# First full version of a post-LN transformer layer (per-token head attention, NF4-quantised SwiGLU FFN) with hand-placed semaphores across all five engines

A Trainium2 kernel in raw Bass, reviewed for correctness before it was run.

## The reference

~~~python
import numpy as np
import jax
import jax.numpy as jnp
def _softmax(x, axis=-1):
    return jax.nn.softmax(x, axis=axis)
def _gelu(x):
    return jax.nn.gelu(x, approximate=True)
def _silu(x):
    return jax.nn.silu(x)
def _sigmoid(x):
    return jax.nn.sigmoid(x)
def _layernorm(x, axis=-1, eps=1e-05):
    m = jnp.mean(x, axis=axis, keepdims=True)
    v = jnp.var(x, axis=axis, keepdims=True)
    return (x - m) / jnp.sqrt(v + eps)
def _scatter_add(tgt, idx, src, axis=0):
    return tgt.at[idx].add(src)
def _segment_sum(src, seg, n):
    return jax.ops.segment_sum(src, seg, n)
kernel_name = 'mk_seq_postln_d1_jaxref_r8_f42381'
def setup_inputs(seed: int=0):
    np.random.seed(seed)
    _w = jnp.asarray
    def _L0_attn_setup():
        import jax, jax.numpy as jnp
        import numpy as np
        HIDDEN = 512
        NUM_HEADS = 32
        HEAD_DIM = HIDDEN // NUM_HEADS
        def _fp8_roundtrip(x):
            return x.astype(jnp.float8_e4m3fn).astype(jnp.float32)
        key = jax.random.key(seed)
        ks = jax.random.split(key, 10)
        B, S = (2, 512)
        hidden_states = jax.random.normal(ks[0], (B, S, HIDDEN), dtype=jnp.float32)
        scale = 0.02
        def lin(kw, kb):
            w = jax.random.normal(kw, (HIDDEN, HIDDEN), dtype=jnp.float32) * scale
            b = jax.random.normal(kb, (HIDDEN,), dtype=jnp.float32) * scale
            return (w, b)
        wq, bq = lin(ks[1], ks[2])
        wk, bk = lin(ks[3], ks[4])
        wv, bv = lin(ks[5], ks[6])
        wl, bl = lin(ks[7], ks[8])
        wq, bq = (_fp8_roundtrip(wq), _fp8_roundtrip(bq))
        wk, bk = (_fp8_roundtrip(wk), _fp8_roundtrip(bk))
        wv, bv = (_fp8_roundtrip(wv), _fp8_roundtrip(bv))
        return {'hidden_states': hidden_states, 'wq': wq, 'bq': bq, 'wk': wk, 'bk': bk, 'wv': wv, 'bv': bv, 'wl': wl, 'bl': bl}
    _L0_attn_in = _L0_attn_setup()
    def _L0_ffn_setup():
        import jax, jax.numpy as jnp
        import numpy as np
        NF4_CODE = jnp.array([-1.0, -0.6961928009986877, -0.5250730514526367, -0.39491748809814453, -0.28444138169288635, -0.18477343022823334, -0.09105003625154495, 0.0, 0.07958029955625534, 0.16093020141124725, 0.24611230194568634, 0.33791524171829224, 0.44070982933044434, 0.5626170039176941, 0.7229568362236023, 1.0], dtype=jnp.float32)
        BLOCKSIZE = 64
        def nf4_quant_dequant(w):
            shape = w.shape
            flat = w.reshape(-1, BLOCKSIZE)
            absmax = jnp.max(jnp.abs(flat), axis=1, keepdims=True)
            normalized = flat / jnp.where(absmax == 0, 1.0, absmax)
            bounds = (NF4_CODE[:-1] + NF4_CODE[1:]) * 0.5
            idx = jnp.searchsorted(bounds, normalized)
            return (NF4_CODE[idx] * absmax).reshape(shape)
        key = jax.random.key(seed)
        k1, k2, k3, kx = jax.random.split(key, 4)
        D, H = (512, 1376)
        scale = 0.02
        w1 = jax.random.normal(k1, (H, D), jnp.float32) * scale
        w2 = jax.random.normal(k2, (H, D), jnp.float32) * scale
        w3 = jax.random.normal(k3, (D, H), jnp.float32) * scale
        x = jax.random.normal(kx, (2, 256, D), jnp.float32)
        return {'x': x, 'w1': w1, 'w2': w2, 'w3': w3}
    _L0_ffn_in = _L0_ffn_setup()
    _d = {'L0_attn_hidden_states': _L0_attn_in['hidden_states'], 'L0_attn_wq': _L0_attn_in['wq'], 'L0_attn_bq': _L0_attn_in['bq'], 'L0_attn_wk': _L0_attn_in['wk'], 'L0_attn_bk': _L0_attn_in['bk'], 'L0_attn_wv': _L0_attn_in['wv'], 'L0_attn_bv': _L0_attn_in['bv'], 'L0_attn_wl': _L0_attn_in['wl'], 'L0_attn_bl': _L0_attn_in['bl'], 'L0_ffn_w1': _L0_ffn_in['w1'], 'L0_ffn_w2': _L0_ffn_in['w2'], 'L0_ffn_w3': _L0_ffn_in['w3']}
    _x0 = _d['L0_attn_hidden_states']
    _d['L0_attn_hidden_states'] = jax.random.normal(jax.random.fold_in(jax.random.key(seed), 1), (4, 512, 512), dtype=_x0.dtype)
    del _x0
    return _d
def reference(L0_attn_hidden_states, L0_attn_wq, L0_attn_bq, L0_attn_wk, L0_attn_bk, L0_attn_wv, L0_attn_bv, L0_attn_wl, L0_attn_bl, L0_ffn_w1, L0_ffn_w2, L0_ffn_w3):
    def _L0_attn_ref(hidden_states, wq, bq, wk, bk, wv, bv, wl, bl):
        import jax, jax.numpy as jnp
        import numpy as np
        HIDDEN = 512
        NUM_HEADS = 32
        HEAD_DIM = HIDDEN // NUM_HEADS
        def _fp8_roundtrip(x):
            return x.astype(jnp.float8_e4m3fn).astype(jnp.float32)
        B, S, E = hidden_states.shape
        H, D = (NUM_HEADS, HEAD_DIM)
        q = (hidden_states @ wq.T + bq).reshape(B, S, H, D)
        k = (hidden_states @ wk.T + bk).reshape(B, S, H, D)
        v = (hidden_states @ wv.T + bv).reshape(B, S, H, D)
        latent = hidden_states @ wl.T + bl
        scores = jnp.einsum('bshd,bstd->bsht', q, k) / np.sqrt(D).astype(np.float32)
        probs = jax.nn.softmax(scores, axis=-1)
        context = jnp.einsum('bsht,bstd->bshd', probs, v).reshape(B, S, E)
        return context
    def _L0_ffn_ref(x, w1, w2, w3):
        import jax, jax.numpy as jnp
        import numpy as np
        NF4_CODE = jnp.array([-1.0, -0.6961928009986877, -0.5250730514526367, -0.39491748809814453, -0.28444138169288635, -0.18477343022823334, -0.09105003625154495, 0.0, 0.07958029955625534, 0.16093020141124725, 0.24611230194568634, 0.33791524171829224, 0.44070982933044434, 0.5626170039176941, 0.7229568362236023, 1.0], dtype=jnp.float32)
        BLOCKSIZE = 64
        def nf4_quant_dequant(w):
            shape = w.shape
            flat = w.reshape(-1, BLOCKSIZE)
            absmax = jnp.max(jnp.abs(flat), axis=1, keepdims=True)
            normalized = flat / jnp.where(absmax == 0, 1.0, absmax)
            bounds = (NF4_CODE[:-1] + NF4_CODE[1:]) * 0.5
            idx = jnp.searchsorted(bounds, normalized)
            return (NF4_CODE[idx] * absmax).reshape(shape)
        dq1 = nf4_quant_dequant(w1)
        dq2 = nf4_quant_dequant(w2)
        dq3 = nf4_quant_dequant(w3)
        gate = jnp.einsum('bsd,hd->bsh', x, dq1)
        up = jnp.einsum('bsd,hd->bsh', x, dq2)
        h = jax.nn.silu(gate) * up
        return jnp.einsum('bsh,dh->bsd', h, dq3)
    x = L0_attn_hidden_states
    x = _layernorm(x + _L0_attn_ref(x, L0_attn_wq, L0_attn_bq, L0_attn_wk, L0_attn_bk, L0_attn_wv, L0_attn_bv, L0_attn_wl, L0_attn_bl), axis=-1)
    x = _layernorm(x + _L0_ffn_ref(x, L0_ffn_w1, L0_ffn_w2, L0_ffn_w3), axis=-1)
    return x
_drawn_inputs = setup_inputs
def setup_inputs(seed=0):
    import zlib
    import numpy as np
    out = dict(_drawn_inputs(seed))
    spreads = {}
    factors = {'L0_attn_wq': 3.195,
     'L0_attn_bq': 8.0,
     'L0_attn_wk': 2.993,
     'L0_attn_bk': 8.0,
     'L0_attn_bv': 8.0}
    for name, (base, spread) in spreads.items():
        noise = np.random.default_rng([zlib.crc32(name.encode()), seed]).standard_normal(out[name].shape)
        drawn = base * np.exp(spread * noise) if base else spread * noise
        out[name] = jnp.asarray(drawn.astype(out[name].dtype))
    for name, factor in factors.items():
        out[name] = (out[name] * factor).astype(out[name].dtype)
    return out
~~~

## The kernel

A first version; none has passed the check yet.

The kernel runs the layer in two phases over eight blocks of 256 tokens. Phase 1 pipelines projection, attention across heads and the first layer norm over consecutive trips, and fits the NF4 quantise-dequantise of the three FFN weights into the gaps. Phase 2 reuses the phase 1 SBUF for the split FFN weights, then runs gate/up, SiLU, down and the second layer norm. Precision is kept with high/low float32r pairs and a three-part bf16 split of q and k, and layouts are changed by storing to internal DRAM and reloading.

~~~python
from contextlib import ExitStack
import numpy as np
import concourse.bass as bass
from concourse import mybir
F32 = mybir.dt.float32
F32R = mybir.dt.float32r
BF16 = mybir.dt.bfloat16
ALU = mybir.AluOpType
ACT = mybir.ActivationFunctionType
AX = mybir.AxisListType
P = 128
NF4 = np.array([-1.0, -0.6961928009986877, -0.5250730514526367, -0.39491748809814453,
                -0.28444138169288635, -0.18477343022823334, -0.09105003625154495, 0.0,
                0.07958029955625534, 0.16093020141124725, 0.24611230194568634,
                0.33791524171829224, 0.44070982933044434, 0.5626170039176941,
                0.7229568362236023, 1.0], dtype=np.float32)
BOUNDS = (NF4[:-1] + NF4[1:]) * np.float32(0.5)
LEVELS = len(BOUNDS)
QBLOCK = 64
EPS = 1e-5
TINY = 1.2e-38
STEEP = float(2.0 ** 64)
def level_bound(i):
    b = BOUNDS[i]
    return float(b if NF4[i + 1] > 0 else np.nextafter(b, np.float32(2.0), dtype=np.float32))
def layer_kernel(nc, x, wq, bq, wk, bk, wv, bv, w1, w2, w3, out):
    B, S, E = x.shape
    T = B * S
    KC = E // P
    H, D = 32, 16
    HID = w1.shape[0]
    NJ = -(-HID // P)
    HLAST = HID - (NJ - 1) * P
    TB = 256
    NB = T // TB
    NT = TB // P
    Q4 = 4
    TI = TB // Q4
    GI = 16
    NG = TI // GI
    Q_TERMS = [0, 0, 0, 1, 1, 2]
    K_TERMS = [0, 1, 2, 0, 1, 0]
    KS = D * len(Q_TERMS)
    QB = HID * E // (P * QBLOCK)
    QN = -(-QB // NB)
    QF = QN * QBLOCK
    QLAP = QN * NB - QB
    N_CONST = 3
    NY = 3
    xf = x.rearrange("b s e -> (b s) e")
    of = out.rearrange("b s e -> (b s) e")
    weights = [w1, w2, w3]
    qk_d = nc.dram_tensor("qk_parts", [2, 3, E, T], BF16, kind="Internal").ap()
    v_d = nc.dram_tensor("v_feature_major", [E, T], F32, kind="Internal").ap()
    xT_d = nc.dram_tensor("x_feature_major", [E, T], F32, kind="Internal").ap()
    ctx_d = nc.dram_tensor("context_feature_major", [E, T], F32, kind="Internal").ap()
    x1_d = nc.dram_tensor("x1_feature_major", [E, T], F32, kind="Internal").ap()
    dq_d = nc.dram_tensor("dequantised", [3, HID * E], F32, kind="Internal").ap()
    def features(t, t0, n=TB):
        return t.rearrange("(c p) t -> p c t", p=P)[:, :, bass.ds(t0, n)]
    with ExitStack() as both, ExitStack() as first:
        def sb(name, shape, dt, stack=first):
            return stack.enter_context(nc.sbuf_tensor(name, shape, dt))
        def sem(name):
            return both.enter_context(nc.semaphore(name))
        def bank(name, n):
            return both.enter_context(nc.psum_tensor(name, [P, n, 512], F32))
        ident = sb("ident", [P, P], F32, both)
        ident_r = sb("ident_r", [P, P], F32R, both)
        mean_w = sb("mean_w", [P, P], F32, both)
        half_neg = sb("half_neg", [P, TB], F32, both)
        bound_b = sb("bound_b", [P, LEVELS], F32, both)
        w_h = sb("w_h", [P, 3, KC, E], F32R)
        w_l = sb("w_l", [P, 3, KC, E], F32R)
        bias = sb("bias", [P, 3, KC], F32)
        x_tok = sb("x_tok", [P, NT, E], F32)
        xT = sb("xT", [P, KC, TB], F32)
        x_h = sb("x_h", [P, KC, TB], F32R)
        x_l = sb("x_l", [P, KC, TB], F32R)
        qk = sb("qk", [P, 2, KC, TB], F32)
        qk_part = sb("qk_part", [P, 2, 3, KC * TB], BF16)
        vT = sb("vT", [P, KC, TB], F32)
        q_st = sb("q_st", [KS, H, TB], BF16)
        k_st = sb("k_st", [KS, H, TB], BF16)
        v_bd = sb("v_bd", [P, Q4, D, TI], F32)
        prob2 = sb("prob2", [P, 2, TI, H], F32)
        prob, probT = prob2[:, 0], prob2[:, 1]
        smax = sb("smax", [P, TI], F32)
        ssum = sb("ssum", [P, TI], F32)
        srec = sb("srec", [P, TI], F32)
        ctx = sb("ctx", [Q4 * D, H, TI], F32)
        y1 = sb("y1", [P, KC, TB], F32)
        ctxT = sb("ctxT", [P, KC, TB], F32)
        sq1 = sb("sq1", [P, KC, TB], F32)
        ve1 = sb("ve1", [P, TB], F32)
        rstd1 = sb("rstd1", [P, TB], F32)
        nf_w = sb("nf_w", [P, 3, QF], F32)
        nf_acc = sb("nf_acc", [P, 3, QF], F32)
        nf_y = sb("nf_y", [P, NY, QF], F32)
        nf_max = sb("nf_max", [P, 3, QN], F32)
        nf_den = sb("nf_den", [P, 3, QN], F32)
        nf_rec = sb("nf_rec", [P, 3, QN], F32)
        wst = prob2[:].rearrange("p a i h -> p a (i h)").rearrange("p a (m e) -> p a m e", e=E)
        first.close()
        second = both
        f1_h = sb("f1_h", [P, 2, KC, NJ * P], F32R, second)
        f1_l = sb("f1_l", [P, 2, KC, NJ * P], F32R, second)
        f3_h = sb("f3_h", [P, NJ, E], F32R, second)
        f3_l = sb("f3_l", [P, NJ, E], F32R, second)
        NS = 2
        stg = sb("stg", [P, NS + 1, KC, P], F32, second)
        x1 = sb("x1", [P, KC, TB], F32, second)
        x1_h = sb("x1_h", [P, KC, TB], F32R, second)
        x1_l = sb("x1_l", [P, KC, TB], F32R, second)
        silu = sb("silu", [P, 2, TB], F32, second)
        hid = sb("hid", [P, 2, TB], F32, second)
        hid_h = sb("hid_h", [P, NJ, TB], F32R, second)
        hid_l = sb("hid_l", [P, NJ, TB], F32R, second)
        st6 = sb("st6", [P, 2, 6], F32, second)
        mv = sb("mv", [P, 2, 2], F32, second)
        ve2 = sb("ve2", [P, 2], F32, second)
        rstd2 = sb("rstd2", [P, 2], F32, second)
        nmr2 = sb("nmr2", [P, 2], F32, second)
        o_tok = sb("o_tok", [P, 2, E], F32, second)
        ps_t = bank("ps_t", 2)
        ps_a = bank("ps_a", 2)
        ps_s = bank("ps_s", 2)
        ps_c = bank("ps_c", 2)
        s_const = sem("s_const")
        s_identr = sem("s_identr")
        s_bias = sem("s_bias")
        s_wload = [sem(f"s_wload{i}") for i in range(3)]
        s_wtr = sem("s_wtr")
        s_wh = sem("s_wh")
        s_wl = sem("s_wl")
        s_x = sem("s_x")
        s_xtr = sem("s_xtr")
        s_xT = sem("s_xT")
        s_xh = sem("s_xh")
        s_xl = sem("s_xl")
        s_proj = sem("s_proj")
        s_evac = sem("s_evac")
        s_part_h = sem("s_part_h")
        s_part_r = sem("s_part_r")
        s_part_m = sem("s_part_m")
        s_part_l = sem("s_part_l")
        s_st_parts = sem("s_st_parts")
        s_st_v = sem("s_st_v")
        s_st_xT = sem("s_st_xT")
        s_ld_stack = sem("s_ld_stack")
        s_ld_v = sem("s_ld_v")
        s_score = sem("s_score")
        s_smax = sem("s_smax")
        s_ssub = sem("s_ssub")
        s_exp = sem("s_exp")
        s_ssum = sem("s_ssum")
        s_srec = sem("s_srec")
        s_norm = sem("s_norm")
        s_probT = sem("s_probT")
        s_pv = sem("s_pv")
        s_ctx = sem("s_ctx")
        s_st_ctx = sem("s_st_ctx")
        s_ld_ln = sem("s_ld_ln")
        s_y = sem("s_y")
        s_mean = sem("s_mean")
        s_cen = sem("s_cen")
        s_sq = sem("s_sq")
        s_var = sem("s_var")
        s_ve = sem("s_ve")
        s_rstd = sem("s_rstd")
        s_x1 = sem("s_x1")
        s_st_x1 = sem("s_st_x1")
        s_nld = [sem(f"s_nld{i}") for i in range(3)]
        s_nmax = sem("s_nmax")
        s_nden = sem("s_nden")
        s_nrec = sem("s_nrec")
        s_nnorm = sem("s_nnorm")
        s_ny = sem("s_ny")
        s_nacc = sem("s_nacc")
        s_ndq = sem("s_ndq")
        s_nst = [sem(f"s_nst{i}") for i in range(3)]
        s_stg = [sem(f"s_stg{i}") for i in range(NS + 1)]
        s_pad = sem("s_pad")
        s_ftr = sem("s_ftr")
        s_fh = sem("s_fh")
        s_fl = sem("s_fl")
        s_x1ld = sem("s_x1ld")
        s_x1h = sem("s_x1h")
        s_x1l = sem("s_x1l")
        s_gu = sem("s_gu")
        s_silu = sem("s_silu")
        s_hid = sem("s_hid")
        s_hh = sem("s_hh")
        s_hl = sem("s_hl")
        s_down = sem("s_down")
        s_bn = sem("s_bn")
        s_mv = sem("s_mv")
        s_ve2 = sem("s_ve2")
        s_rstd2 = sem("s_rstd2")
        s_nmr2 = sem("s_nmr2")
        s_o = sem("s_o")
        s_out = sem("s_out")
        def wait(eng, s, value):
            if not (isinstance(value, int) and value <= 0):
                eng.wait_ge(s, value)
        def waits(eng, *pairs):
            for s, v in pairs:
                if not isinstance(v, int):
                    eng.compute_val(v)
            for s, v in pairs:
                wait(eng, s, v)
        def hold(eng, s, value):
            eng.wait_ge(s_const, N_CONST)
            wait(eng, s, value)
        def phase_1_over(eng):
            eng.wait_ge(s_st_x1, 16 * NB)
            for w in range(3):
                eng.wait_ge(s_nst[w], 16 * NB)
        def iterations(eng, body):
            body(0, True, False, False)
            body(1, True, True, False)
            with eng.Fori(2, NB) as n:
                body(n, True, True, True)
            body(NB, False, True, True)
            body(NB + 1, False, False, True)
        def nf_slice(n):
            return 0 if isinstance(n, int) and n == 0 else (n * QN - QLAP) * QBLOCK
        def nf_view(t, at):
            return t.rearrange("(p f) -> p f", p=P)[:, bass.ds(at, QF)]
        def gu(j):
            return (ps_a, ps_s)[(j // 2) % 2][:, j % 2]
        block = both.enter_context(nc.Block())
        prep = [(w, j) for j in range(NJ) for w in range(3)]
        prep_slot = []
        prep_count = []
        used = [0] * (NS + 1)
        turn = 0
        for w, j in prep:
            if j == NJ - 1:
                s = NS
            else:
                s = turn % NS
                turn += 1
            prep_slot.append(s)
            used[s] += 1
            prep_count.append(used[s])
        prep_prev = []
        for i, s in enumerate(prep_slot):
            before = [k for k in range(i) if prep_slot[k] == s]
            prep_prev.append(before[-1] + 1 if before else 0)
        @block.sync
        def _(sp):
            for i, w in enumerate((wq, wk, wv)):
                if i == 2:
                    sp.wait_ge(s_wtr, KC)
                sp.dma_start(wst[:, i % 2], w.rearrange("(m p) e -> p m e", p=P)).then_inc(s_wload[i], 16)
            for i, v in enumerate((bq, bk, bv)):
                sp.dma_start(bias[:, i, :], v.rearrange("(c p) -> p c", p=P), allow_slow_non_contiguous=True
                             ).then_inc(s_bias, 16)
            def body(n):
                known = isinstance(n, int)
                proj, before = not known or n < NB, not known or 1 <= n <= NB
                ln, tail = not known or 2 <= n <= NB + 1, not known or n >= 3
                def store_dequantised(m, w):
                    at = sp.snap(nf_slice(m)) if not known else nf_slice(m)
                    wait(sp, s_ndq, 3 * m + w + 1)
                    sp.dma_start(nf_view(dq_d[w], at), nf_acc[:, w]).then_inc(s_nst[w], 16)
                def token(v):
                    if not known:
                        for size in (1, 2, 4):
                            sp.compute_val(v * size)
                    return v
                if proj:
                    t0 = token(n * TB)
                    wait(sp, s_xtr, n)
                    sp.dma_start(x_tok[:], xf[bass.ds(t0, TB), :].rearrange("(k p) e -> p k e", p=P)
                                 ).then_inc(s_x, 16)
                if before:
                    store_dequantised(n - 1, 1)
                if tail:
                    m = n - 3
                    t0 = token(m * TB)
                    wait(sp, s_x1, m + 1)
                    sp.dma_start(features(x1_d, t0), y1[:]).then_inc(s_st_x1, 16)
                if before:
                    store_dequantised(n - 1, 2)
                    t0 = [token((n - 1) * TB + q * TI) for q in range(Q4)]
                    waits(sp, (s_pv, NG * (n - 1)), (s_st_v, 16 * n))
                    for q in range(Q4):
                        sp.dma_start(v_bd[32 * q:32 * q + 32, q],
                                     v_d.rearrange("(t d) s -> t d s", d=D)[:, :, bass.ds(t0[q], TI)]
                                     ).then_inc(s_ld_v, 16)
                if ln:
                    m = n - 2
                    t0 = [token(m * TB + q * TI) for q in range(Q4)]
                    wait(sp, s_ctx, NG * (m + 1))
                    for q in range(Q4):
                        sp.dma_start(ctx_d.rearrange("(h d) s -> d h s", d=D)[:, :, bass.ds(t0[q], TI)],
                                     ctx[D * q:D * q + D]).then_inc(s_st_ctx, 16)
                    waits(sp, (s_y, m), (s_st_ctx, 16 * Q4 * (m + 1)))
                    sp.dma_start(ctxT[:], features(ctx_d, t0[0])).then_inc(s_ld_ln, 16)
                    wait(sp, s_st_x1, 16 * m)
                    sp.dma_start(y1[:], features(xT_d, t0[0])).then_inc(s_ld_ln, 16)
                if proj:
                    t0 = token(n * TB)
                    wait(sp, s_xT, n + 1)
                    sp.dma_start(features(xT_d, t0), xT[:]).then_inc(s_st_xT, 16)
                    wait(sp, s_part_l, 2 * (n + 1))
                    for i in range(2):
                        for part in range(3):
                            sp.dma_start(features(qk_d[i, part], t0),
                                         qk_part[:, i, part].rearrange("p (c t) -> p c t", c=KC)
                                         ).then_inc(s_st_parts, 16)
                    wait(sp, s_evac, 6 * (n + 1))
                    sp.dma_start(features(v_d, t0), vT[:]).then_inc(s_st_v, 16)
                    waits(sp, (s_st_parts, 6 * 16 * (n + 1)), (s_score, NG * n))
                    for i, (stack, terms) in enumerate(((q_st, Q_TERMS), (k_st, K_TERMS))):
                        for r, part in enumerate(terms):
                            sp.dma_start(stack[D * r:D * r + D],
                                         qk_d[i, part].rearrange("(h d) s -> d h s", d=D)[:, :, bass.ds(t0, TB)]
                                         ).then_inc(s_ld_stack, 16)
                    store_dequantised(n, 0)
            for n in range(3):
                body(n)
            with sp.Fori(3, NB) as n:
                body(n)
            for n in range(NB, NB + 3):
                body(n)
            phase_1_over(sp)
            sp.wait_ge(s_pad, 1)
            for i, (w, j) in enumerate(prep):
                wait(sp, s_ftr, prep_prev[i])
                rows = HLAST if j == NJ - 1 else P
                src = dq_d[w]
                s = prep_slot[i]
                if w < 2:
                    view = src.rearrange("(h e) -> h e", e=E)[j * P:j * P + rows, :]
                    sp.dma_start(stg[0:rows, s].rearrange("p c k -> p (c k)"), view).then_inc(s_stg[s], 16)
                else:
                    view = src.rearrange("(c p h) -> p c h", p=P, h=HID)[:, :, j * P:j * P + rows]
                    sp.dma_start(stg[:, s, :, 0:rows], view).then_inc(s_stg[s], 16)
            def token(v):
                return v if isinstance(v, int) else sp.snap(v)
            def ffn(n):
                t0 = token(n * TB)
                wait(sp, s_x1l, n)
                sp.dma_start(x1[:], features(x1_d, t0)).then_inc(s_x1ld, 16)
                if not (isinstance(n, int) and n == 0):
                    store(n - 1)
            def store(n):
                for k in range(NT):
                    t0 = token(n * TB + k * P)
                    wait(sp, s_o, NT * n + k + 1)
                    sp.dma_start(of[bass.ds(t0, P), :], o_tok[:, k]).then_inc(s_out, 16)
            ffn(0)
            with sp.Fori(1, NB) as n:
                ffn(n)
            store(NB - 1)
            sp.wait_ge(s_out, 16 * NT * NB)
        @block.gpsimd
        def _(pool):
            pool.memset(ident[:], 0.0).then_inc(s_const, 1)
            pool.memset(mean_w[:], 1.0 / E).then_inc(s_const, 1)
            pool.memset(half_neg[:], -0.5).then_inc(s_const, 1)
            pool.wait_ge(s_const, N_CONST)
            pool.affine_select(out=ident[:], in_=ident[:], compare_op=ALU.not_equal, fill=1.0, base=0,
                               pattern=[[-1, P]], channel_multiplier=1).then_inc(s_const, 1)
            pool.memset(v_bd[:], 0.0).then_inc(s_const, 1)
            for i in range(LEVELS):
                pool.memset(bound_b[:, i:i + 1], -level_bound(i) * STEEP).then_inc(s_const, 1)
            def body(n, proj, att, ln):
                if proj:
                    for w in range(3):
                        pool.wait_ge(s_nrec, 3 * n + w + 1)
                        pool.wait_ge(s_nld[w], 16 * (n + 1))
                        v = nf_w[:, w].rearrange("p (b k) -> p b k", k=QBLOCK)
                        pool.tensor_tensor(v, v, nf_rec[:, w].unsqueeze(2).to_broadcast([P, QN, QBLOCK]),
                                           ALU.mult).then_inc(s_nnorm, 1)
                def dequantise(w):
                    pool.wait_ge(s_nacc, 3 * LEVELS * n + LEVELS * (w + 1))
                    v = nf_acc[:, w].rearrange("p (b k) -> p b k", k=QBLOCK)
                    pool.tensor_tensor(v, v, nf_max[:, w].unsqueeze(2).to_broadcast([P, QN, QBLOCK]),
                                       ALU.mult).then_inc(s_ndq, 1)
                if proj:
                    dequantise(0)
                    dequantise(1)
                if ln:
                    pool.wait_ge(s_ve, n - 1)
                    pool.tensor_tensor(rstd1[:], ve1[:], half_neg[:], ALU.pow).then_inc(s_rstd, 1)
                if proj:
                    dequantise(2)
            iterations(pool, body)
            def ffn(n):
                for k in range(NT):
                    pool.wait_ge(s_ve2, NT * n + k + 1)
                    pool.tensor_tensor(rstd2[:, k:k + 1], ve2[:, k:k + 1], half_neg[:, 0:1], ALU.pow
                                       ).then_inc(s_rstd2, 1)
            ffn(0)
            with pool.Fori(1, NB) as n:
                ffn(n)
        @block.scalar
        def _(act):
            act.wait_ge(s_const, N_CONST + 2 + LEVELS)
            act.activation(ident_r[:], ident[:], ACT.Copy).then_inc(s_identr, 1)
            for i in range(3 * KC):
                act.wait_ge(s_wtr, i + 1)
                act.activation(w_h[:, i // KC, i % KC], ps_s[:, i % 2], ACT.Copy).then_inc(s_wh, 1)
            act.wait_ge(s_bias, 48)
            def body(n, proj, att, ln):
                level = [0]
                def steep(k):
                    for _ in range(k):
                        w, i = divmod(level[0], LEVELS)
                        if i == 0:
                            act.wait_ge(s_nnorm, 3 * n + w + 1)
                        at = 3 * LEVELS * n + level[0]
                        wait(act, s_nacc, at - NY + 1)
                        act.activation(nf_y[:, level[0] % NY], nf_w[:, w], ACT.Identity,
                                       bias=bound_b[:, i:i + 1], scale=STEEP).then_inc(s_ny, 1)
                        level[0] += 1
                if proj:
                    at = nf_slice(n) if isinstance(n, int) else act.snap(nf_slice(n))
                    for w in range(3):
                        wait(act, s_ny, 3 * LEVELS * (n - 1) + LEVELS * (w + 1))
                        act.dma_start(nf_w[:, w], nf_view(weights[w].rearrange("a b -> (a b)"), at)
                                      ).then_inc(s_nld[w], 16)
                    wait(act, s_st_xT, 16 * n)
                    act.wait_ge(s_xtr, n + 1)
                    act.activation(xT[:].rearrange("p c t -> p (c t)"), ps_t[:].rearrange("p a b -> p (a b)"),
                                   ACT.Copy).then_inc(s_xT, 1)
                    act.wait_ge(s_xT, n + 1)
                    wait(act, s_proj, 6 * n)
                    act.activation(x_h[:], xT[:], ACT.Copy).then_inc(s_xh, 1)
                    for u in range(6):
                        i, half = divmod(u, 2)
                        act.wait_ge(s_proj, 6 * n + u + 1)
                        if u == 0:
                            wait(act, s_part_l, 2 * n)
                        if u == 4:
                            wait(act, s_st_v, 16 * n)
                        for a in range(2):
                            c = 2 * half + a
                            dst = qk[:, i, c] if i < 2 else vT[:, c]
                            e = act.activation(dst, ps_a[:, u % 2, a * TB:a * TB + TB], ACT.Identity,
                                               bias=bias[:, i, c:c + 1])
                        e.then_inc(s_evac, 1)
                        steep(2)
                    for i in range(2):
                        act.wait_ge(s_evac, 6 * n + 2 * i + 2)
                        if i == 0:
                            wait(act, s_st_parts, 6 * 16 * n)
                        act.activation(qk_part[:, i, 0], qk[:, i].rearrange("p c t -> p (c t)"), ACT.Copy
                                       ).then_inc(s_part_h, 1)
                    steep(LEVELS - 12)
                    for i in range(2):
                        act.wait_ge(s_part_r, 2 * n + i + 1)
                        act.activation(qk_part[:, i, 1], qk[:, i].rearrange("p c t -> p (c t)"), ACT.Copy
                                       ).then_inc(s_part_m, 1)
                if att:
                    b = n - 1
                    for g in range(NG):
                        act.wait_ge(s_ssub, NG * b + g + 1)
                        act.activation(prob[:, g * GI:(g + 1) * GI], prob[:, g * GI:(g + 1) * GI], ACT.Exp,
                                       scale=1.0 / float(np.sqrt(np.float32(D)))).then_inc(s_exp, 1)
                if ln:
                    act.wait_ge(s_cen, n - 1)
                    act.activation(sq1[:], y1[:], ACT.Square).then_inc(s_sq, 1)
                for g in range(NG):
                    if att:
                        b = n - 1
                        act.wait_ge(s_pv, NG * b + g + 1)
                        if g == 0:
                            wait(act, s_st_ctx, 16 * Q4 * b)
                        act.activation(ctx[:, :, g * GI:(g + 1) * GI],
                                       ps_c[0:Q4 * D, g % 2].rearrange("p (i h) -> p h i", h=H),
                                       ACT.Copy).then_inc(s_ctx, 1)
                    if proj:
                        steep(4)
                if proj:
                    steep(3 * LEVELS - level[0])
            iterations(act, body)
            phase_1_over(act)
            for i, (w, j) in enumerate(prep):
                act.wait_ge(s_ftr, i + 1)
                src = ps_s[:, i % 2] if i % 4 < 2 else ps_a[:, i % 2]
                if w < 2:
                    dst, src = f1_h[:, w, :, j * P:(j + 1) * P], src.rearrange("p (c k) -> p c k", c=KC)
                else:
                    dst = f3_h[:, j]
                act.activation(dst, src, ACT.Copy).then_inc(s_fh, 1)
            def ffn(n):
                act.wait_ge(s_x1ld, 16 * (n + 1))
                wait(act, s_down, NT * n)
                act.activation(x1_h[:], x1[:], ACT.Copy).then_inc(s_x1h, 1)
                def high(j):
                    act.wait_ge(s_hid, NJ * n + j + 1)
                    act.activation(hid_h[:, j], hid[:, j % 2], ACT.Copy).then_inc(s_hh, 1)
                for j in range(NJ):
                    at = NJ * n + j
                    act.wait_ge(s_gu, at + 1)
                    wait(act, s_hid, at - 1)
                    act.activation(silu[:, j % 2], gu(j)[:, 0:TB], ACT.Silu).then_inc(s_silu, 1)
                    if j:
                        high(j - 1)
                high(NJ - 1)
                for k in range(NT):
                    act.wait_ge(s_nmr2, NT * n + k + 1)
                    wait(act, s_out, 16 * (NT * (n - 1) + k + 1))
                    act.activation(o_tok[:, k], ps_c[:, k], ACT.Identity,
                                   bias=nmr2[:, k:k + 1], scale=rstd2[:, k:k + 1]).then_inc(s_o, 1)
            ffn(0)
            with act.Fori(1, NB) as n:
                ffn(n)
        @block.tensor
        def _(pe):
            pe.wait_ge(s_const, N_CONST + 2)
            for i in range(3):
                pe.wait_ge(s_wload[i], 16)
                for c in range(KC):
                    wait(pe, s_wl, i * KC + c - 1)
                    for m in range(KC):
                        t = pe.transpose(ps_s[:, (i * KC + c) % 2, m * P:(m + 1) * P],
                                         wst[:, i % 2, m, c * P:(c + 1) * P], ident[:])
                    t.then_inc(s_wtr, 1)
            pe.wait_ge(s_wl, 3 * KC)
            pe.wait_ge(s_wh, 3 * KC)
            def three(dst, wh, wl, rh, rl, start, stop):
                pe.matmul(dst, wh, rh, start=start, stop=False)
                pe.matmul(dst, wh, rl, start=False, stop=False)
                return pe.matmul(dst, wl, rh, start=False, stop=stop)
            def body(n, proj, att, ln):
                if proj:
                    pe.wait_ge(s_x, 16 * (n + 1))
                    wait(pe, s_ve, n - 2)
                    wait(pe, s_xT, n)
                    for c in range(KC):
                        for k in range(NT):
                            t = pe.transpose(ps_t[:].rearrange("p a b -> p (a b)")[:, c * TB + k * P:c * TB + k * P + P],
                                             x_tok[:, k, c * P:(c + 1) * P], ident[:])
                    t.then_inc(s_xtr, 1)
                    pe.wait_ge(s_xh, n + 1)
                    pe.wait_ge(s_xl, n + 1)
                    for u in range(6):
                        i, half = divmod(u, 2)
                        wait(pe, s_evac, 6 * n + u - 1)
                        for a in range(2):
                            m = 2 * half + a
                            for c in range(KC):
                                t = three(ps_a[:, u % 2, a * TB:a * TB + TB],
                                          w_h[:, i, c, m * P:(m + 1) * P], w_l[:, i, c, m * P:(m + 1) * P],
                                          x_h[:, c], x_l[:, c], c == 0, c == KC - 1)
                        t.then_inc(s_proj, 1)
                if att:
                    b = n - 1
                    pe.wait_ge(s_ld_stack, 16 * 12 * (b + 1))
                    for g in range(NG):
                        wait(pe, s_ssub, NG * b + g - 1)
                        for i in range(GI):
                            for q in range(Q4):
                                s = q * TI + g * GI + i
                                t = pe.matmul(ps_s[32 * q:32 * q + 32, g % 2, i * H:(i + 1) * H],
                                              q_st[:, :, s], k_st[:, :, s], start=True, stop=True)
                        t.then_inc(s_score, 1)
                if ln:
                    pe.wait_ge(s_y, n - 1)
                    if proj:
                        pe.wait_ge(s_xT, n + 1)
                    for c in range(KC):
                        t = pe.matmul(ps_t[:, 0, 0:TB], mean_w[:], y1[:, c], start=(c == 0), stop=(c == KC - 1))
                    t.then_inc(s_mean, 1)
                if att:
                    b = n - 1
                    pe.wait_ge(s_ld_v, 16 * Q4 * (b + 1))
                    for g in range(NG):
                        pe.wait_ge(s_probT, NG * b + g + 1)
                        wait(pe, s_ctx, NG * b + g - 1)
                        for i in range(GI):
                            at = g * GI + i
                            t = pe.matmul(ps_c[0:Q4 * D, g % 2, i * H:(i + 1) * H],
                                          v_bd[:].rearrange("p a d i -> p (a d) i")[:, :, at],
                                          probT[:, at], start=True, stop=True)
                        t.then_inc(s_pv, 1)
                if ln:
                    pe.wait_ge(s_sq, n - 1)
                    for c in range(KC):
                        t = pe.matmul(ps_t[:, 1, 0:TB], mean_w[:], sq1[:, c], start=(c == 0), stop=(c == KC - 1))
                    t.then_inc(s_var, 1)
            iterations(pe, body)
            phase_1_over(pe)
            for i, (w, j) in enumerate(prep):
                pe.wait_ge(s_stg[prep_slot[i]], 16 * prep_count[i])
                wait(pe, s_fl, i - 3)
                dst = ps_s[:, i % 2] if i % 4 < 2 else ps_a[:, i % 2]
                for c in range(KC):
                    t = pe.transpose(dst[:, c * P:(c + 1) * P], stg[:, prep_slot[i], c], ident[:])
                t.then_inc(s_ftr, 1)
            pe.wait_ge(s_fh, len(prep))
            pe.wait_ge(s_fl, len(prep))
            pe.wait_ge(s_identr, 1)
            def ffn(n):
                pe.wait_ge(s_x1h, n + 1)
                pe.wait_ge(s_x1l, n + 1)
                for j in range(NJ):
                    at = NJ * n + j
                    wait(pe, s_hid, at - 3 if j > 3 else NJ * n)
                    for w in range(2):
                        for c in range(KC):
                            t = three(gu(j)[:, w * TB:(w + 1) * TB],
                                      f1_h[:, w, c, j * P:(j + 1) * P], f1_l[:, w, c, j * P:(j + 1) * P],
                                      x1_h[:, c], x1_l[:, c], c == 0, c == KC - 1)
                    t.then_inc(s_gu, 1)
                pe.wait_ge(s_hh, NJ * (n + 1))
                pe.wait_ge(s_hl, NJ * (n + 1))
                for k in range(NT):
                    tok = slice(k * P, (k + 1) * P)
                    wait(pe, s_o, NT * (n - 1) + k + 1)
                    for j in range(NJ):
                        t = three(ps_c[:, k], hid_h[:, j, tok], hid_l[:, j, tok], f3_h[:, j], f3_l[:, j],
                                  j == 0, j == NJ - 1)
                        if j == 0:
                            for c in range(KC):
                                for part in (x1_h, x1_l):
                                    pe.matmul(ps_c[:, k, c * P:(c + 1) * P], part[:, c, tok], ident_r[:],
                                              start=False, stop=False, skip_group_check=True)
                    t.then_inc(s_down, 1)
            ffn(0)
            with pe.Fori(1, NB) as n:
                ffn(n)
        @block.vector
        def _(dve):
            for i in range(3 * KC):
                dve.wait_ge(s_wh, i + 1)
                dve.tensor_tensor(w_l[:, i // KC, i % KC], ps_s[:, i % 2], w_h[:, i // KC, i % KC].bitcast(F32),
                                  ALU.subtract).then_inc(s_wl, 1)
            def body(n, proj, att, ln):
                def scales():
                    for w in range(3):
                        dve.wait_ge(s_nld[w], 16 * (n + 1))
                        wait(dve, s_ndq, 3 * (n - 1) + w + 1)
                        dve.tensor_reduce(nf_max[:, w], nf_w[:, w].rearrange("p (b k) -> p b k", k=QBLOCK),
                                          AX.X, ALU.max, apply_absolute_value=True).then_inc(s_nmax, 1)
                    for w in range(3):
                        dve.wait_ge(s_nmax, 3 * n + w + 1)
                        dve.tensor_scalar(nf_den[:, w], nf_max[:, w], TINY, None, ALU.max).then_inc(s_nden, 1)
                    for w in range(3):
                        dve.wait_ge(s_nden, 3 * n + w + 1)
                        dve.reciprocal(nf_rec[:, w], nf_den[:, w]).then_inc(s_nrec, 1)
                def chain(w):
                    wait(dve, s_nst[w], 16 * n)
                    for i in range(LEVELS):
                        at = 3 * LEVELS * n + LEVELS * w + i
                        dve.wait_ge(s_ny, at + 1)
                        y, acc = nf_y[:, (LEVELS * w + i) % NY], nf_acc[:, w]
                        if i == 0:
                            dve.tensor_scalar(acc, y, float(NF4[1]), float(NF4[0]), ALU.min, ALU.max
                                              ).then_inc(s_nacc, 1)
                        else:
                            dve.wait_ge(s_nacc, at)
                            dve.scalar_tensor_tensor(out=acc, in0=y, scalar=float(NF4[i + 1]), in1=acc,
                                                     op0=ALU.min, op1=ALU.max).then_inc(s_nacc, 1)
                if proj:
                    dve.wait_ge(s_xh, n + 1)
                    wait(dve, s_proj, 6 * n)
                    dve.tensor_tensor(x_l[:], xT[:], x_h[:].bitcast(F32), ALU.subtract).then_inc(s_xl, 1)
                    scales()
                    chain(0)
                    for i in range(2):
                        dve.wait_ge(s_part_h, 2 * n + i + 1)
                        v = qk[:, i].rearrange("p c t -> p (c t)")
                        dve.tensor_tensor(v, v, qk_part[:, i, 0], ALU.subtract).then_inc(s_part_r, 1)
                    for i in range(2):
                        dve.wait_ge(s_part_m, 2 * n + i + 1)
                        dve.tensor_tensor(qk_part[:, i, 2], qk[:, i].rearrange("p c t -> p (c t)"),
                                          qk_part[:, i, 1], ALU.subtract).then_inc(s_part_l, 1)
                if ln:
                    m = n - 2
                    dve.wait_ge(s_ld_ln, 32 * (m + 1))
                    dve.tensor_tensor(y1[:], y1[:], ctxT[:], ALU.add).then_inc(s_y, 1)
                if att:
                    b = n - 1
                    def part(t, g):
                        return t[:, g * GI:(g + 1) * GI]
                    def wide(t, g):
                        return part(t, g).unsqueeze(2).to_broadcast([P, GI, H])
                    def shift(g):
                        dve.wait_ge(s_score, NG * b + g + 1)
                        s = ps_s[:, g % 2].rearrange("p (i t) -> p i t", t=H)
                        dve.tensor_reduce(part(smax, g), s, AX.X, ALU.max).then_inc(s_smax, 1)
                        dve.wait_ge(s_smax, NG * b + g + 1)
                        dve.tensor_tensor(part(prob, g), s, wide(smax, g), ALU.subtract).then_inc(s_ssub, 1)
                    def normalise(g):
                        dve.wait_ge(s_exp, NG * b + g + 1)
                        dve.tensor_reduce(part(ssum, g), part(prob, g), AX.X, ALU.add).then_inc(s_ssum, 1)
                        dve.wait_ge(s_ssum, NG * b + g + 1)
                        dve.reciprocal(part(srec, g), part(ssum, g)).then_inc(s_srec, 1)
                        dve.wait_ge(s_srec, NG * b + g + 1)
                        dve.tensor_tensor(part(prob, g), part(prob, g), wide(srec, g), ALU.mult).then_inc(s_norm, 1)
                        dve.wait_ge(s_norm, NG * b + g + 1)
                        if g == 0:
                            wait(dve, s_pv, NG * b)
                        dve.transpose(part(probT, g).rearrange("p i h -> p (i h)"),
                                      part(prob, g).rearrange("p i h -> p (i h)")).then_inc(s_probT, 1)
                    shift(0)
                    shift(1)
                    for g in range(NG):
                        normalise(g)
                        if g + 2 < NG:
                            shift(g + 2)
                if ln:
                    dve.wait_ge(s_mean, n - 1)
                    dve.tensor_tensor(y1[:], y1[:], ps_t[:, 0, 0:TB].unsqueeze(1).to_broadcast([P, KC, TB]),
                                      ALU.subtract).then_inc(s_cen, 1)
                if proj:
                    chain(1)
                if ln:
                    dve.wait_ge(s_var, n - 1)
                    dve.tensor_scalar(ve1[:], ps_t[:, 1, 0:TB], EPS, None, ALU.add).then_inc(s_ve, 1)
                if proj:
                    chain(2)
                if ln:
                    dve.wait_ge(s_rstd, n - 1)
                    dve.tensor_tensor(y1[:], y1[:], rstd1[:].unsqueeze(1).to_broadcast([P, KC, TB]),
                                      ALU.mult).then_inc(s_x1, 1)
            iterations(dve, body)
            phase_1_over(dve)
            dve.memset(stg[:, NS], 0.0).then_inc(s_pad, 1)
            for i, (w, j) in enumerate(prep):
                dve.wait_ge(s_fh, i + 1)
                src = ps_s[:, i % 2] if i % 4 < 2 else ps_a[:, i % 2]
                if w < 2:
                    at = (slice(None), w, slice(None), slice(j * P, (j + 1) * P))
                    hi, lo = f1_h[at], f1_l[at]
                    src = src.rearrange("p (c k) -> p c k", c=KC)
                else:
                    hi, lo = f3_h[:, j], f3_l[:, j]
                dve.tensor_tensor(lo, src, hi.bitcast(F32), ALU.subtract).then_inc(s_fl, 1)
            def ffn(n):
                dve.wait_ge(s_x1h, n + 1)
                wait(dve, s_down, NT * n)
                dve.tensor_tensor(x1_l[:], x1[:], x1_h[:].bitcast(F32), ALU.subtract).then_inc(s_x1l, 1)
                def low(j):
                    dve.wait_ge(s_hh, NJ * n + j + 1)
                    dve.tensor_tensor(hid_l[:, j], hid[:, j % 2], hid_h[:, j].bitcast(F32), ALU.subtract
                                      ).then_inc(s_hl, 1)
                for j in range(NJ):
                    at = NJ * n + j
                    dve.wait_ge(s_silu, at + 1)
                    wait(dve, s_hl, at - 1)
                    dve.tensor_tensor(hid[:, j % 2], silu[:, j % 2], gu(j)[:, TB:2 * TB], ALU.mult
                                      ).then_inc(s_hid, 1)
                    if j:
                        low(j - 1)
                low(NJ - 1)
                for k in range(NT):
                    at = NT * n + k + 1
                    dve.wait_ge(s_down, at)
                    dve.bn_stats(st6[:, k], ps_c[:, k]).then_inc(s_bn, 1)
                    hold(dve, s_bn, at)
                    dve.bn_aggr(mv[:, k], st6[:, k]).then_inc(s_mv, 1)
                    dve.wait_ge(s_mv, at)
                    dve.tensor_scalar(ve2[:, k:k + 1], mv[:, k, 1:2], EPS, None, ALU.add).then_inc(s_ve2, 1)
                    dve.wait_ge(s_rstd2, at)
                    wait(dve, s_o, at - NT)
                    dve.scalar_tensor_tensor(out=nmr2[:, k:k + 1], in0=mv[:, k, 0:1], scalar=-1.0,
                                             in1=rstd2[:, k:k + 1], op0=ALU.mult, op1=ALU.mult
                                             ).then_inc(s_nmr2, 1)
            ffn(0)
            with dve.Fori(1, NB) as n:
                ffn(n)
_INS = ["L0_attn_hidden_states", "L0_attn_wq", "L0_attn_bq", "L0_attn_wk", "L0_attn_bk", "L0_attn_wv",
        "L0_attn_bv", "L0_ffn_w1", "L0_ffn_w2", "L0_ffn_w3"]
def kernel(**inputs):
    import concourse.bacc as _bacc
    from concourse.bass_utils import run_bass_kernel_spmd as _run
    nc = _bacc.Bacc("TRN2", target_bir_lowering=False, num_devices=1)
    arrays, args = {}, []
    for name in _INS:
        a = np.ascontiguousarray(inputs[name])
        arrays[f"in_{name}"] = a
        args.append(nc.dram_tensor(f"in_{name}", a.shape, mybir.dt.from_np(a.dtype), kind="ExternalInput").ap())
    shape = inputs["L0_attn_hidden_states"].shape
    args.append(nc.dram_tensor("out_0", shape, F32, kind="ExternalOutput").ap())
    layer_kernel(nc, *args)
    r = _run(nc, [arrays], core_ids=[0])
    return r.results[0]["out_0"]
~~~

## The check

The check is the build for the chip, then a run in the instruction-level simulator with its race detector on. The run must end, and the outputs must be finite and agree with the reference within bounds. The ways it can end:

A. it passes
B. a data race: two accesses to the same memory (SBUF, PSUM or DRAM) that nothing orders, a PSUM bank conflict among them
C. a semaphore race: a wait that different increments can meet, or an increment or clear that is not ordered with a wait and can change what the wait sees
D. deadlock or hang: instructions wait on each other for ever, whether the build finds the cycle, the simulator stops, or the run times out
E. NaN or inf turns up in an output or on the way
F. wrong values: finite, but they differ from the reference by more than the check allows
G. a read of memory that was never written or still holds another tile's data, or an access out of bounds
H. the build refuses the kernel: no space, an operand or instruction that the hardware rules do not allow, or a check of the builder such as low-precision accumulation
I. the chip stops the program with an error

## The review, before the run

**Space.** Phase 1 needs about 207 KB per partition and phase 2 about 187 KB, under the roughly 208 KiB usable. The four `bank(...)` calls take all eight PSUM banks. About 80 semaphores are used.

**PSUM.** These rotations were checked and are safe:
- Projection: `wait(pe, s_evac, 6 * n + u - 1)` frees the bank of u-2.
- Scores: `s_ssub` at `NG * b + g - 1`. PV: `s_ctx` at `NG * b + g - 1`.
- `ps_t`: the transposes wait for `s_ve` at n-2 and `s_xT` at n. The mean matmul waits for `s_y` and `s_xT`.
- Prep uses four banks with `s_fl` at i-3. Gate/up uses four banks with `s_hid` at at-3.
- Groups sharing a bank run one after another, so a later `start=True` never cuts an open sum.

**Deadlock.** Trips 0, 1, a middle trip, 8 and 9 were walked.
- ACT issues 12+3 levels before it waits for `s_part_r`, which covers `chain(0)`. It then issues 16 and 14, for 45 in all.
- PV g=2 needs ctx g=0, which follows `s_cen`. That needs the mean matmul, which PE issues before PV.
- SP's waits in trip n look back to trip n-1, or to work that does not need later SP steps. No cycle was found.

**Values.**
- The steep clamp matches `searchsorted` left, because `level_bound` moves the bound up where the code is not positive.
- Blocks 9 and 10 of each row are quantised twice with equal values, and `s_nst` orders the two stores.
- In the last w3 tile, columns 96–127 of `stg` keep finite w2 data. The matching `hid` rows are exactly zero, so the product is zero.
- The head layout (`v_bd`, 32×32 transposes, `ctx`) gives the intended sum.

**DRAM round trips.** The Trainium skill page "DMA: Bandwidth & Descriptors" says that two DMAs on one queue are not ordered, and that only the completion semaphore orders them.
- `qk_d`: SP waits for `s_st_parts`. `v_d`: `s_st_v` at 16n. `ctx_d`: `s_st_ctx`. `x1_d` and `dq_d`: `phase_1_over`. All are safe.
- `xT_d`: SP stores block m in trip m with `s_st_xT`, and reloads it in trip m+2 by `sp.dma_start(y1[:], features(xT_d, t0[0]))`. SP never waits for `s_st_xT`. The only wait is ACT's `wait(act, s_st_xT, 16 * n)`, inside `if proj`.
- For m ≤ 6 the order is indirect. ACT trip m+1 waits for 16(m+1), then signals `s_ctx` up to 4(m+1), which SP awaits.
- For m = 7, ACT's trip 8 is `body(NB, False, True, True)`, so that wait is not issued. The largest value ever awaited is 112, and the eighth store brings the semaphore to 128. The reload of block 7 in SP trip 9 has no ordering with its store.

The same store also reads SBUF `xT`, at roughly 56–60 KB per partition. In phase 2 those bytes lie in `f1_l` (about 47.7–92.7 KB), which DVE writes. `phase_1_over` checks only `s_st_x1` and `s_nst`, not `s_st_xT`. In time the store finishes long before, so values would be right, but the race detector works on ordering.

**Second doubtful place.** `s_out` is shared by both stores of a block. ACT's wait for k=0 at 16(2n-1) can be met by partial counts from both stores in flight. This comes later, at `ffn(1)`. Some other concurrently awaited DMAs have their own semaphores (`s_wload`, `s_nld`, `s_nst`, `s_stg`).

**Builder risk.** Pool `ALU.pow` in `tensor_tensor`, DVE transpose of fp32, K=96 matmuls into partition 96, and tensors used after `first.close()` all depend on builder acceptance.

Least trusted place: the `xT_d` reload of the last block. It escapes only if the detector treats DMAs of one queue as completing in order, since SP later awaits `s_st_parts` on that queue.

Chances: A 27%, B 46%, C 8%, D 3%, E 1%, F 4%, G 3%, H 7%, I 1%.

Forecast: B

## The result

The version failed with a semaphore race.

~~~text
SemaphoreRace: Activation (I-1515) waits for semaphore $181 s_out >= 16, which can be met by SP (I-498) (incremented it to 16) and also by SP (I-508) (incremented it to 32): on hardware the wait may pass after either.
~~~

## The repair

A later version passed the same check. Against the failing version:

~~~diff
--- before.py
+++ after.py
@@ -199,7 +199,7 @@
         s_rstd2 = sem("s_rstd2")
         s_nmr2 = sem("s_nmr2")
         s_o = sem("s_o")
-        s_out = sem("s_out")
+        s_out = [sem(f"s_out{k}") for k in range(NT)]
         def wait(eng, s, value):
             if not (isinstance(value, int) and value <= 0):
                 eng.wait_ge(s, value)
@@ -351,12 +351,13 @@
                 for k in range(NT):
                     t0 = token(n * TB + k * P)
                     wait(sp, s_o, NT * n + k + 1)
-                    sp.dma_start(of[bass.ds(t0, P), :], o_tok[:, k]).then_inc(s_out, 16)
+                    sp.dma_start(of[bass.ds(t0, P), :], o_tok[:, k]).then_inc(s_out[k], 16)
             ffn(0)
             with sp.Fori(1, NB) as n:
                 ffn(n)
             store(NB - 1)
-            sp.wait_ge(s_out, 16 * NT * NB)
+            for k in range(NT):
+                sp.wait_ge(s_out[k], 16 * NB)
         @block.gpsimd
         def _(pool):
             pool.memset(ident[:], 0.0).then_inc(s_const, 1)
@@ -505,7 +506,7 @@
                 high(NJ - 1)
                 for k in range(NT):
                     act.wait_ge(s_nmr2, NT * n + k + 1)
-                    wait(act, s_out, 16 * (NT * (n - 1) + k + 1))
+                    wait(act, s_out[k], 16 * n)
                     act.activation(o_tok[:, k], ps_c[:, k], ACT.Identity,
                                    bias=nmr2[:, k:k + 1], scale=rstd2[:, k:k + 1]).then_inc(s_o, 1)
             ffn(0)
~~~

## Why

**The fault.** The two stores of a block count on one semaphore, and ACT tries to tell them apart by its value. SP issues them in `store(n)`, for k = 0 and 1:

`sp.dma_start(of[bass.ds(t0, P), :], o_tok[:, k]).then_inc(s_out, 16)`

Before it rewrites `o_tok[:, k]`, ACT waits:

`wait(act, s_out, 16 * (NT * (n - 1) + k + 1))`

NT is 2. For n = 0 the values are -16 and 0, so `wait` emits nothing. For n = 1 and k = 0, the first trip of the `Fori`, the value is 16 · (2 · 0 + 0 + 1) = 16. Only this trip and this k give 16, so I-1515 is that wait. The wait means "the k = 0 store of block 0 is done".

**Order of events.**
1. In `ffn(0)` ACT writes `o_tok[:, 0]` and `o_tok[:, 1]`, which brings `s_o` to 1 and then 2.
2. SP's stores of block 0 wait for `s_o` >= 1 and >= 2. Both can be issued before ACT reaches its wait in `ffn(1)`. Nothing makes the k = 1 store wait for the k = 0 store to complete.
3. In the tool's run the increments took `s_out` to 16 (I-498) and to 32 (I-508). By count these are the k = 0 and k = 1 stores of block 0.
4. With both in flight, a mixture of their partial increments can supply the 16. The wait therefore does not prove that `o_tok[:, 0]` is free. The message reports this as a wait that may pass after either increment.

By the code, the next wait is no better. For n = 1 and k = 1 the value is 32. The third store (block 1, k = 0) needs `s_o` >= 3, which ACT signals just before that wait. The tool stopped at the first case.

**The repair.** `s_out = [sem(f"s_out{k}") for k in range(NT)]`, the store's `.then_inc(s_out[k], 16)` and `wait(act, s_out[k], 16 * n)` cure the fault together.

On `s_out[0]` the first 16 can come only from block 0. The next store on it, block 1 with k = 0, waits for `s_o` >= 3. ACT raises `s_o` to 3 only with the activation that follows its own wait. The same holds for k = 1 with `s_o` >= 4, and for every later n. So when ACT waits, no later store can be in flight on that semaphore. The counts also agree: block n needs the n earlier stores of its k, which is 16n.

This is a real ordering and does not merely quiet the checker. The changed final wait on SP, `sp.wait_ge(s_out[k], 16 * NB)`, only follows from `s_out` having become a list. The old total, `16 * NT * NB` = 256, needed every store and was not ambiguous.

**Not settled.** The repair leaves `xT_d`, `s_st_xT` and `phase_1_over` untouched, and the later version passed the race detector. The reload of `xT_d` that the review suspected is therefore not what the check objects to. Nothing shown says why the detector accepts it. One candidate is that SP's later full-count wait on `s_st_parts` covers the store. No run isolates this.

## On a chip

The hazard is real on a chip: the Trainium skill page "DMA: Bandwidth & Descriptors" says that when two DMAs in flight share one semaphore, a threshold meant for the earlier one can pass on early engine completions of the later one, and reports stale data from this on trn2. Here ACT could overwrite `o_tok[:, 0]` while the store of the previous block still reads it, which would put wrong rows in the output. By the code the wait comes after a whole further block of FFN work, so the stores have probably finished by then; no chip run is shown.

## The review in hindsight

The review named the cause: "`s_out` is shared by both stores of a block. ACT's wait for k=0 at 16(2n-1) can be met by partial counts from both stores in flight." That is the fault the tool reported, and the review placed the wait rightly at `ffn(1)`. It still gave C 8% and chose B, because it ranked the `xT_d` reload first and that comes earlier in the program.

The step that went wrong is "The reload of block 7 in SP trip 9 has no ordering with its store." It left its own way out untested: "It escapes only if the detector treats DMAs of one queue as completing in order, since SP later awaits `s_st_parts` on that queue."

The code offered that test. In each trip with `proj` the `xT_d` store is issued before the six `qk_d` stores, and `(s_st_parts, 6 * 16 * (n + 1))` then demands their full count. The DMA page says that each engine's increment lands only after that engine's earlier writes. All these stores are 128 partitions wide, which by that page means all 16 engines. The full count therefore argues that the `xT_d` store had landed too. Whether the detector reasons this way is not shown.

The `s_out` suspicion had no such line to close it: 16 is a partial count with 32 possible in flight. It deserved to be ranked above the `xT_d` suspicion.

## What to carry to other kernels

When several DMAs increment one semaphore and a consumer waits for an intermediate value, check whether a later DMA can be issued before that wait has passed. If it can, and nothing makes it wait for the earlier DMA to complete, the count does not say which transfer finished. Give each buffer slot in flight its own semaphore, and check that the slot's next DMA depends on an event after the wait. Where a wait is for a full total, check that no further DMA on that semaphore can be issued before the wait has passed, unless it is made to wait for the counted ones to complete.
